# A change to a kernel

A Trainium2 kernel in raw Bass. Each change is traced through the code before it is run; then its result is given, and at the end why.

## The inputs

From the reference program:

~~~python
kernel_name = 'mk_adj_ffn_d1_adj_r2_af7ca8'
~~~

The reference program's inputs, by name, type and shape:

~~~text
x: float32 [16, 512, 128]
adj: int32 [16, 512, 512]
L0_gnn_W: float32 [128, 128]
L0_gnn_a: float32 [1, 256]
L0_ffn_Wr: float32 [128, 8]
L0_ffn_br: float32 [8]
L0_ffn_W1: float32 [8, 128, 256]
L0_ffn_b1: float32 [8, 256]
L0_ffn_W2: float32 [8, 256, 128]
L0_ffn_b2: float32 [8, 128]
L0_ffn_gamma: float32 [128]
L0_ffn_beta: float32 [128]
~~~

## The kernel

This version passes the check below. Parts that the changes do not touch are left out, as marked.

~~~python
from contextlib import ExitStack
import concourse.bass as bass
from concourse import mybir
F32 = mybir.dt.float32
F32R = mybir.dt.float32r
BF16 = mybir.dt.bfloat16
I32 = mybir.dt.int32
U32 = mybir.dt.uint32
ALU = mybir.AluOpType
ACT = mybir.ActivationFunctionType
AX_X = mybir.AxisListType.X
P = 128
MASKED = float(2**53)
ALPHA = 0.2
LN_EPS = 1e-5
CAPACITY_FACTOR = 1.25
TOP_K = 2
def batch_at(half, n):
    h = half + n // 2
    return 2 * h + n % 2, h, n % 2
def gat_moe_kernel(nc, x, adj, gnn_w, gnn_a, w_router, b_router, w1, b1, w2, b2, gamma, beta, out):
    B, N, D = x.shape
    E, _, F = w1.shape
    T = N // P
# ... lines 25 to 28 left out
    assert D == P and N == BANK and T * T == 16 and B % 2 == 0 and B >= 8 and KC == 4
    capacity = float(-(-int(B * N * CAPACITY_FACTOR) // E))
    x_dram = x.rearrange("b (t p) d -> b p t d", t=T)
    out_dram = out.rearrange("b (t p) d -> b p t d", t=T)
    adj_dram = adj.rearrange("b (t p) j -> b p t j", t=T)
    with ExitStack() as ctx:
# ... lines 35 to 38 left out
        def sem(name):
            return ctx.enter_context(nc.semaphore(name))
        x_all = sb("x_all", [P, B, T * D])
        x1_all = sb("x1_all", [P, B, T * D])
        x2t_all = sb("x2t_all", [P, B, N])
# ... lines 44 to 56 left out
        mask = sb("mask", [P, T, N], BF16)
        xnt = sb("xnt", [P, N])
        whx = [sb(f"whx{i}", [P, T, WHX]) for i in range(2)]
        masked_dst = sb("masked_dst", [P, T, N])
        leaky = sb("leaky", [P, T, N])
        logit = sb("logit", [P, T, N])
        prob_t = sb("prob_t", [P, T, N])
# ... lines 64 to 74 left out
        rstd12 = [sb(f"rstd12_{i}", [P, 2, T]) for i in range(2)]
# ... lines 76 to 81 left out
        nb2 = [sb(f"nb2_{i}", [P, T]) for i in range(2)]
# ... lines 83 to 103 left out
        top_w = sb("top_w", [B, 4])
        onehot = sb("onehot", [B, TOP_K, E])
        w_diag = sb("w_diag", [B, B, TOP_K])
        onehot_t = sb("onehot_t", [E, B, TOP_K])
        w_dense_t = sb("w_dense_t", [E, B])
        top_exp = sb("top_exp", [B, 2])
        r_neg = sb("r_neg", [B, 1])
        gate_bc = sb("gate_bc", [P, B * TOP_K])
        b1_sel = sb("b1_sel", [P, FC, B * TOP_K])
        b2_rows = sb("b2_rows", [B, D])
        b2_spread = nc.dram_tensor("b2_spread", [B, D], F32, kind="Internal")
        w1_parts = sb("w1_parts", [P, E, 2, F], F32R)
        w2r = [sb(f"w2r{i}", [P, TOP_K, FC, D]) for i in range(2)]
        w2s = [sb(f"w2s{i}", [P, TOP_K, FC, D]) for i in range(2)]
# ... lines 118 to 124 stand in the diff
            h_exp = early("h_exp", [P, T * D])
            x1_part = early("x1_part", [P, T * D])
        b2_mix = sb("b2_mix", [P, B, D])
        x2t_hi = [sb(f"x2t_hi{i}", [P, N], F32R) for i in range(2)]
        x2t_lo = [sb(f"x2t_lo{i}", [P, N], F32R) for i in range(2)]
        w1_pair = [sb(f"w1_pair{i}", [P, TOP_K, 2, F], F32R) for i in range(2)]
        sb("after_attention", [P, 3 * T * D])
        hidden = [masked_dst, leaky]
        spare = [buf[:].rearrange("p t (u n) -> p (t u) n", u=N // P)[:, q * T:(q + 1) * T, :].rearrange("p t d -> p (t d)")
                 for buf in (logit, prob_t) for q in range(T)]
        zs, zn, out_sb, zg = spare[0:2], spare[2:4], spare[4:6], spare[6]
        banks = psum("banks", [P, 8, BANK])
        tr_ps = banks[:, 0, :]
        dst_ps = banks[:, 1, :]
# ... lines 139 to 149 left out
        s_adj = [sem("adj_loaded0"), sem("adj_loaded1")]
# ... lines 151 to 161 left out
        s_n2 = sem("norm2_bias")
# ... lines 163 to 166 left out
        s_wh = sem("whx_ready")
        s_dst = sem("dst_in_psum")
        s_mask = sem("mask_ready")
        s_md = sem("masked_dst_ready")
        s_shift = sem("row_shift_chain")
        s_leaky = sem("leaky_ready")
        s_logit = sem("logit_ready")
        s_lt = sem("logits_transposed")
        s_prob = sem("probs_ready")
        s_av = sem("attended")
        s_inv = sem("inverse_sums_ready")
        s_hatt = sem("h_att_ready")
        s_hexp = sem("h_exp_ready")
        s_x1 = sem("x1_ready")
# ... lines 181 to 188 stand in the diff
        s_rps = sem("router_psum")
        s_rdve = sem("router_vector")
        s_ract = sem("router_scalar")
        s_idx = sem("top_idx_ready")
        s_b2_row = sem("b2_rows_ready")
        s_b2_out = sem("b2_rows_spread")
        s_b2mix = [sem("b2_mix_loaded0"), sem("b2_mix_loaded1")]
        s_n2e = sem("norm2_end_chain")
        s_pick = [sem("first_w1_copied0"), sem("first_w1_copied1")]
        s_x1b = sem("x1b_ready")
        s_x2e = sem("x2_end_vector_tiles")
        s_x2ea = sem("x2_end_scalar_tiles")
        s_w1raw = sem("w1_raw_loaded")
# ... lines 202 to 226 left out
        def pipeline(engine, step, first, last, lead, lag):
            lo = first + lead + (first + lead) % 2
            hi = last - lag + 1
            hi -= hi % 2
            for i in range(first, lo):
                step(0, i)
            with engine.Fori(lo // 2, hi // 2) as half:
                step(half, 0)
                step(half, 1)
            for i in range(hi, last + 1):
                step(0, i)
        def in_range(half, n, last=B - 1):
            return not isinstance(half, int) or 0 <= 2 * half + n <= last
        s_met = {e.engine: sem(f"waits_met_{name}") for name, e in
                 (("sync", nc.sync), ("gpsimd", nc.gpsimd), ("vector", nc.vector), ("scalar", nc.scalar), ("tensor", nc.tensor))}
        router_steps = {}
# ... lines 243 to 249 stand in the diff
        B2_FIRST = 4
        def past(half, b, k):
            return not isinstance(half, int) or b >= k
        def waits_met(engine):
            engine.sem_inc(s_met[engine.engine], 1)
        def wait_x2(engine, half, b):
            if isinstance(half, int) and b >= END:
                engine.wait_ge(s_x2e, 2 if b == END else 2 + T)
                if b == END:
                    if engine.engine == nc.sync.engine:
# ... lines 260 to 269 stand in the diff
            def load_rows(half, n):
                b, h, par = batch_at(half, n)
                if past(half, b, 2):
                    sp.wait_ge(s_xt_ps, b - 1)
                    waits_met(sp)
                    sp.wait_ge(s_bn1, PAIRS * (b - 1))
                    waits_met(sp)
                sp.dma_start(x_rows[par][:], x_dram[b]).then_inc(s_xr[par], 16)
            def load_x(half, n):
                b, h, par = batch_at(half, n)
                if past(half, b, 2):
# ... lines 281 to 292 stand in the diff
                waits_met(sp)
                sp.wait_ge(s_x1, 2 * b + 2)
                waits_met(sp)
                sp.dma_start(x_all[:, b, :], x2s[par][:]).then_inc(s_x2k[par], 16)
            sp.dma_start(gnn_w_sb[:], gnn_w).then_inc(s_gw, 16)
            sp.dma_start(a_src[:], gnn_a[0:1, 0:D].rearrange("a d -> d a")).then_inc(s_gw, 16)
# ... lines 299 to 307 stand in the diff
            load_x(0, 1)
            def load_small():
                sp.dma_start(beta_less_one[:], beta.rearrange("(a d) -> a d", a=1).to_broadcast([P, D])).then_inc(s_gb, 16)
                sp.dma_start(gamma_bc[:], gamma.rearrange("(a d) -> a d", a=1).to_broadcast([P, D])).then_inc(s_gb, 16)
                sp.dma_start(wr_sb[:], w_router).then_inc(s_rw, 16)
                sp.dma_start(br_sb[:], b_router.rearrange("(a e) -> a e", a=1).to_broadcast([B, E])).then_inc(s_rw, 16)
# ... lines 314 to 321 stand in the diff
                    load_rows(half, n + 4)
                if in_range(half, n + 3) and past(half, n + 3, 2):
                    load_x(half, n + 3)
            step(0, -1)
            step(0, 0)
            step(0, 1)
            load_small()
            pipeline(sp, step, 2, LAST, LEAD + FIRST - 2, LAG)
            for b in range(B - 3, B):
                keep_x2(0, b)
            def load_w1(b):
                par = b % 2
                if b >= 2:
# ... lines 335 to 346 left out
            sp.wait_ge(s_x2t_ps, B)
            for par in range(2):
                sp.wait_ge(s_x2k[par], 16 * (B // 2))
# ... lines 350 to 365 left out
            for t in range(T):
                sp.wait_ge(s_o_last, t + 1)
                sp.dma_start(out_dram[B - 1, :, t, :], out_sb[1][:, t * D:(t + 1) * D]).then_inc(s_out_last, 16)
            sp.wait_ge(s_out_last, 16 * T)
            sp.wait_ge(s_store[0], 16 * (B // 2))
            sp.wait_ge(s_store[1], 16 * (B // 2 - 1))
        @block.gpsimd
        def _(pool):
            nc.gpsimd.memset(ident[:], 0.0).then_inc(s_ident, 1)
            pool.wait_ge(s_ident, 1)
            nc.gpsimd.affine_select(out=ident[:], in_=ident[:], compare_op=ALU.not_equal, fill=1.0, base=0,
                                    pattern=[[-1, P]], channel_multiplier=1).then_inc(s_const, 1)
            nc.gpsimd.memset(minus_half[:], -0.5).then_inc(s_const, 1)
# ... lines 379 to 384 stand in the diff
                first = in_range(half, n)
                second = in_range(half, n - NORM_LAG, END - 1)
                kinds = slice(0 if first else 1, 2 if second else 1)
                bn, rstd = bn12[par], rstd12[par]
                if past(half, b, 1):
                    pool.wait_ge(s_norm, base)
                if first:
                    if past(half, b, 2):
                        pool.wait_ge(s_wh, T * (b - 1))
                    pool.wait_ge(s_bn1, PAIRS * b + PAIRS)
                if second:
                    b2n = b - NORM_LAG
# ... lines 397 to 404 stand in the diff
                                        ALU.add).then_inc(s_norm, 1)
                if second:
                    nc.gpsimd.tensor_scalar(nm2[:], bn[:, 1, :, 1], -1.0, 0.0, ALU.mult, ALU.add).then_inc(s_n2, 1)
                pool.wait_ge(s_norm, base + 1)
                nc.gpsimd.tensor_tensor(rstd[:, kinds, :], var12[:, kinds, :],
                                        minus_half[:].unsqueeze(1).to_broadcast([P, 2, T])[:, kinds, :],
                                        ALU.pow).then_inc(s_norm, 1)
                if second:
                    pool.wait_ge(s_norm, base + 2)
                    pool.wait_ge(s_n2, 2 * b2n + 1)
                    nc.gpsimd.tensor_tensor(nb2[par][:], nm2[:], rstd[:, 1, :], ALU.mult).then_inc(s_n2, 1)
            def row_shifts(half, n):
                b, h, par = batch_at(half, n)
# ... lines 418 to 422 left out
                waits_met(pool)
                nc.gpsimd.tensor_scalar(src_alpha[:], src, ALPHA, 0.0, ALU.mult, ALU.add).then_inc(s_shift, 1)
                pool.wait_ge(s_md, T * b + T)
                nc.gpsimd.tensor_tensor(z_max[:], src, dst_max[:], ALU.add).then_inc(s_shift, 1)
                pool.wait_ge(s_shift, base + 2)
                waits_met(pool)
                nc.gpsimd.tensor_scalar(z_alpha[:], z_max[:], ALPHA, 0.0, ALU.mult, ALU.add).then_inc(s_shift, 1)
                nc.gpsimd.tensor_scalar(z_pos[:], z_max[:], 0.0, 1.0 - ALPHA, ALU.max, ALU.mult).then_inc(s_shift, 1)
                pool.wait_ge(s_shift, base + 4)
                nc.gpsimd.tensor_tensor(row_max[:], z_pos[:], z_alpha[:], ALU.add).then_inc(s_shift, 1)
# ... lines 433 to 435 left out
            def norm2_before_last():
                pool.wait_ge(s_n2, 2 * END)
                pool.wait_ge(s_mv2, T)
                nc.gpsimd.tensor_scalar(veps2[:], mv2[0][:, :, 1], LN_EPS, 1.0, ALU.add, ALU.mult).then_inc(s_n2e, 1)
                nc.gpsimd.tensor_scalar(nm2[:], mv2[0][:, :, 0], -1.0, 0.0, ALU.mult, ALU.add).then_inc(s_n2e, 1)
                pool.wait_ge(s_n2e, 2)
                nc.gpsimd.tensor_tensor(rstd2[0][:], veps2[:], minus_half[:], ALU.pow).then_inc(s_n2e, 1)
                pool.wait_ge(s_n2e, 3)
                nc.gpsimd.tensor_tensor(nb2_end[:], nm2[:], rstd2[0][:], ALU.mult).then_inc(s_n2e, 1)
            def norm2_last_tile(t):
                if t == 0:
                    pool.wait_ge(s_n2e, 4)
                pool.wait_ge(s_mv2, T + t + 1)
                nc.gpsimd.tensor_scalar(veps2[:, t:t + 1], mv2[1][:, t, 1:2], LN_EPS, 1.0, ALU.add, ALU.mult).then_inc(s_n2e, 1)
                pool.wait_ge(s_n2e, 5 + 2 * t)
                nc.gpsimd.tensor_tensor(rstd2[1][:, t:t + 1], veps2[:, t:t + 1], minus_half[:, t:t + 1],
                                        ALU.pow).then_inc(s_n2e, 1)
            def step(half, n):
                if in_range(half, n + 2, END - 1 + NORM_LAG):
# ... lines 455 to 464 stand in the diff
                norm2_last_tile(t)
            pool.wait_ge(s_gb, 32)
            nc.gpsimd.tensor_scalar(beta_less_one[:], beta_less_one[:], -1.0, 1.0, ALU.add, ALU.mult).then_inc(s_const, 1)
            pool.wait_ge(s_const, 4)
            pool.wait_ge(s_idx, 1)
            e = pool.value_load(top_idx[0:1, 1:2], min_val=0, max_val=E - 1)
            pool.wait_ge(s_w1lo, 2)
            nc.gpsimd.tensor_copy(w1_pair[0][:, 1], w1_parts[:, e]).then_inc(s_pick[1], 1)
            pool.wait_ge(s_b2_row, 1)
            nc.gpsimd.dma_start(b2_spread[:, :], b2_rows[:]).then_inc(s_b2_out, 16)
            pool.wait_ge(s_b2_out, 16)
            for i, part in enumerate((slice(0, B2_FIRST), slice(B2_FIRST, B))):
                nc.gpsimd.dma_start(b2_mix[:, part, :], b2_spread[part, :].rearrange("(a b) d -> a b d", a=1).to_broadcast(
                    [P, part.stop - part.start, D])).then_inc(s_b2mix[i], 16)
            def norm3(half, n):
# ... lines 480 to 486 left out
                waits_met(pool)
                nc.gpsimd.tensor_scalar(veps3[:], mv3[par][:, :, 1], LN_EPS, 1.0, ALU.add, ALU.mult).then_inc(s_pch3, 1)
                nc.gpsimd.tensor_scalar(nm3[:], mv3[par][:, :, 0], -1.0, 0.0, ALU.mult, ALU.add).then_inc(s_pch3, 1)
# ... lines 490 to 492 left out
                nc.gpsimd.tensor_tensor(nb3[par][:], nm3[:], rstd3[par][:], ALU.mult).then_inc(s_pch3, 1)
# ... lines 494 to 496 left out
            pipeline(pool, step2, 0, B - 2, 4, 3)
# ... lines 498 to 500 left out
            for t in range(T):
                pool.wait_ge(s_mv3_last, t + 1)
                nc.gpsimd.tensor_scalar(veps3[:, t:t + 1], mv3[par][:, t, 1:2], LN_EPS, 1.0, ALU.add,
                                        ALU.mult).then_inc(s_pow_last, 1)
# ... lines 505 to 508 left out
        def _(dve):
# ... lines 510 to 518 left out
            def stats1(half, n):
# ... lines 520 to 523 left out
                waits_met(dve)
# ... lines 525 to 527 left out
            def make_mask(half, n):
                b, h, par = batch_at(half, n)
                dve.wait_ge(s_adj[par], 16 * h + 16)
                if past(half, b, 1):
                    dve.wait_ge(s_md, T * b)
                waits_met(dve)
                nc.vector.tensor_scalar(mask[:], adj_sb[par][:], 0.0, -MASKED, ALU.is_le, ALU.mult).then_inc(s_mask, 1)
            def masked_max(half, n, t):
                b, h, par = batch_at(half, n)
                if t == 0:
                    dve.wait_ge(s_mask, b + 1)
# ... lines 539 to 544 left out
                waits_met(dve)
                nc.vector.tensor_tensor_reduce(out=masked_dst[:, t, :], in0=mask[:, t, :], in1=dst_ps, scale=1.0,
                                               scalar=-3e38, op0=ALU.add, op1=ALU.max,
                                               accum_out=dst_max[:, t:t + 1]).then_inc(s_md, 1)
            def logits(half, n, t):
# ... lines 550 to 555 left out
                nc.vector.scalar_tensor_tensor(out=logit[:, t, :], in0=masked_dst[:, t, :],
                                               scalar=shift_pos[:, t:t + 1], in1=leaky[:, t, :],
                                               op0=ALU.add, op1=ALU.max).then_inc(s_logit, 1)
# ... lines 559 to 564 left out
            def residual_pos(half, n):
                b, h, par = batch_at(half, n)
                dve.wait_ge(s_x[par], 16 * h + 16)
                if past(half, b, 1):
                    dve.wait_ge(s_x1, 2 * b)
                dve.wait_ge(s_hatt, T * b + T)
                waits_met(dve)
                nc.vector.scalar_tensor_tensor(out=x1_part[:], in0=h_att[:].rearrange("p t d -> p (t d)"), scalar=0.0,
                                               in1=x_all[:, b, :], op0=ALU.max, op1=ALU.add).then_inc(s_x1, 1)
            def residual_neg(half, n):
                b, h, par = batch_at(half, n)
                dve.wait_ge(s_hexp, b + 1)
                dve.wait_ge(s_x1, 2 * b + 1)
                waits_met(dve)
                nc.vector.scalar_tensor_tensor(out=x1_all[:, b, :], in0=h_exp[:], scalar=1.0, in1=x1_part[:],
                                               op0=ALU.min, op1=ALU.add).then_inc(s_x1, 1)
            def aggregate2(half, b, par):
                dve.wait_ge(s_bn2e, T)
                for t in range(T):
                    nc.vector.bn_aggr(mv2[par][:, t, :], bn2[:, t, :]).then_inc(s_mv2, 1)
            def stats2(half, n):
                b, h, par = batch_at(half, n)
                dve.wait_ge(s_x1, 2 * b + 2)
                if past(half, b, 2):
                    dve.wait_ge(s_n2, 2 * (b - 1))
                waits_met(dve)
                for t in range(0, T, 2):
                    nc.vector.bn_stats(bn12[1 - par][:, 1, t:t + 2, :].rearrange("p t k -> p (t k)"),
                                       x1_all[:, b, t * D:(t + 2) * D].rearrange("p (t d) -> p d t", t=2)).then_inc(s_bn2, 1)
            def stats2_before_last():
# ... lines 595 to 612 stand in the diff
                dve.wait_ge(s_n2e, 3)
                for t in range(1, T, 2):
                    tile = slice(t * D, (t + 1) * D)
                    nc.vector.tensor_scalar(x2s[0][:, tile], x1_all[:, END, tile], mv2[0][:, t, 0:1], rstd2[0][:, t:t + 1],
                                            ALU.subtract, ALU.mult).then_inc(s_x2e, 1)
            def scale_x2_last(t):
                tile = slice(t * D, (t + 1) * D)
                if t == 0:
                    dve.wait_ge(s_x2t_ps, END)
                    dve.wait_ge(s_x2k[1], 16 * (END // 2))
                dve.wait_ge(s_n2e, 6 + 2 * t)
                nc.vector.tensor_scalar(x2s[1][:, tile], x1_all[:, B - 1, tile], mv2[1][:, t, 0:1], rstd2[1][:, t:t + 1],
                                        ALU.subtract, ALU.mult).then_inc(s_x2e, 1)
            def split_w1_lo(part):
                es = slice(part * E // 2, (part + 1) * E // 2)
                dve.wait_ge(s_w1hi, part + 1)
                nc.vector.tensor_tensor(w1_parts[:, es, 1, :], w1_parts[:, es, 1, :].bitcast(F32),
                                        w1_parts[:, es, 0, :].bitcast(F32), ALU.subtract).then_inc(s_w1lo, 1)
            def step(half, n):
                if in_range(half, n):
                    masked_max(half, n, 2)
                if in_range(half, n - 2, B - 2):
                    residual_pos(half, n - 2)
                if in_range(half, n):
                    masked_max(half, n, 3)
                if in_range(half, n - 2, B - 2):
                    residual_neg(half, n - 2)
                if in_range(half, n - 2, END - 1):
                    stats2(half, n - 2)
                if in_range(half, n + 3):
# ... lines 643 to 650 stand in the diff
                    invert_sums(half, n - 1)
                if in_range(half, n):
                    logits(half, n, 1)
                if in_range(half, n):
                    logits(half, n, 2)
                if in_range(half, n + 1):
                    masked_max(half, n + 1, 0)
                if in_range(half, n + 1):
                    masked_max(half, n + 1, 1)
                if in_range(half, n):
                    logits(half, n, 3)
            stats1(0, 0)
            stats1(0, 1)
            make_mask(0, 0)
# ... lines 665 to 667 left out
            step(0, 0)
            split_w1_lo(0)
            step(0, 1)
            split_w1_lo(1)
            pipeline(dve, step, 2, B - 2, LEAD + FIRST - 2, (B - 1) - (LAST + 1 - LAG))
# ... lines 673 to 685 left out
            def residual_pos_tile(t):
                b, tile = B - 1, slice(t * D, (t + 1) * D)
# ... lines 688 to 690 left out
                nc.vector.scalar_tensor_tensor(out=x1_part[:, tile], in0=h_att[:, t, :], scalar=0.0,
                                               in1=x_all[:, b, tile], op0=ALU.max, op1=ALU.add).then_inc(s_x1, 1)
            def residual_neg_tile(t):
                b, tile = B - 1, slice(t * D, (t + 1) * D)
                dve.wait_ge(s_hexp, b + t + 1)
                dve.wait_ge(s_x1, 2 * b + 2 * t + 1)
                nc.vector.scalar_tensor_tensor(out=x1_all[:, b, tile], in0=h_exp[:, tile], scalar=1.0,
                                               in1=x1_part[:, tile], op0=ALU.min, op1=ALU.add).then_inc(s_x1, 1)
            def stats_tile(t):
                b, tile = B - 1, slice(t * D, (t + 1) * D)
                dve.wait_ge(s_x1, 2 * b + 2 * t + 2)
                if t == 0:
                    dve.wait_ge(s_mv2, T)
                nc.vector.bn_stats(bn2[:, t, :], x1_all[:, b, tile]).then_inc(s_bn2e, 1)
            def aggregate_tile(t):
                dve.wait_ge(s_bn2e, T + t + 1)
                nc.vector.bn_aggr(mv2[1][:, t, :], bn2[:, t, :]).then_inc(s_mv2, 1)
# ... lines 708 to 714 stand in the diff
            invert_sums(0, B - 2)
            logits(0, B - 1, 1)
            logits(0, B - 1, 2)
            residual_pos(0, B - 2)
            logits(0, B - 1, 3)
            residual_neg(0, B - 2)
            stats2_before_last()
# ... lines 722 to 728 stand in the diff
            aggregate_tile(0)
            invert_tile(2)
            residual_pos_tile(1)
            residual_neg_tile(1)
            stats_tile(1)
            aggregate_tile(1)
            invert_tile(3)
            residual_pos_tile(2)
            residual_neg_tile(2)
            scale_x2_before_last()
            stats_tile(2)
            aggregate_tile(2)
            residual_pos_tile(3)
# ... lines 742 to 751 left out
            def row_softmax(src, dst, s, n_act):
                link(nc.vector.reduce_max(s[:, 0:1], src, AX_X))
                link(nc.vector.tensor_scalar(s[:, 1:2], s[:, 0:1], -1.0, None, ALU.mult))
                dve.wait_ge(s_ract, n_act)
                link(nc.vector.reciprocal(s[:, 3:4], s[:, 2:3]))
                link(nc.vector.tensor_scalar(dst, r_exp[:], s[:, 3:4], None, ALU.mult))
# ... lines 758 to 762 left out
            link(nc.vector.scalar_tensor_tensor(out=r_logit[:], in0=r_ps[0:B, 0:E], scalar=1.0 / N, in1=br_sb[:],
                                                op0=ALU.mult, op1=ALU.add))
            link(nc.vector.reduce_max(r_s1[:, 0:1], r_logit[:], AX_X))
            link(nc.vector.tensor_scalar(r_s1[:, 1:2], r_s1[:, 0:1], -1.0, None, ALU.mult))
# ... lines 767 to 770 left out
            link(nc.vector.tensor_scalar(r_weight[:], r_exp[:], r_s1[:, 3:4], None, ALU.mult))
# ... lines 772 to 774 left out
            link(nc.vector.tensor_scalar(r_scale[:], r_scale[:], capacity / N, 1.0, ALU.mult, ALU.min))
            link(nc.vector.tensor_tensor(r_scaled[:], r_weight[:], r_scale[:], ALU.mult))
            link(nc.vector.max(top_val[:], r_scaled[:]))
            nc.vector.max_index(top_idx[:], top_val[:], r_scaled[:]).then_inc(s_idx, 1)
            link(nc.vector.tensor_scalar(r_neg[:], top_val[:, 0:1], -1.0, None, ALU.mult))
# ... lines 780 to 788 left out
            link(nc.vector.tensor_scalar(top_w[:, 0:1], top_exp[:, 1:2], 1.0, r_s2[:, 3:4], ALU.subtract, ALU.mult))
# ... lines 790 to 794 left out
            link(nc.vector.tensor_scalar(top_w[:, 0:1], top_w[:, 1:2], 1.0, None, ALU.add))
            link(nc.vector.reciprocal(top_w[:, 2:3], top_w[:, 0:1]))
            link(nc.vector.tensor_tensor(top_w[:, 3:4], top_w[:, 2:3], top_w[:, 1:2], ALU.mult))
            for k in range(TOP_K):
                link(nc.vector.tensor_scalar(w_diag[:, :, k], ident[0:B, 0:B], top_w[:, 2 + k:3 + k], None, ALU.mult))
# ... lines 800 to 806 left out
            link(nc.vector.tensor_tensor(onehot_t[:], onehot_t[:],
                                         gate_bc[0:E].rearrange("e (b k) -> e b k", k=TOP_K), ALU.mult))
            link(nc.vector.tensor_tensor(w_dense_t[:], onehot_t[:, :, 0], onehot_t[:, :, 1], ALU.add))
# ... lines 810 to 812 left out
            def add_b2(half, n):
# ... lines 814 to 816 left out
                nc.vector.tensor_tensor(x_all[:, b, :].rearrange("p (t d) -> p t d", t=T),
                                        x_all[:, b, :].rearrange("p (t d) -> p t d", t=T),
                                        b2_mix[:, b, :].unsqueeze(1).to_broadcast([P, T, D]), ALU.add).then_inc(s_x2b, 1)
            def add_beta(half, n):
                b, h, par = batch_at(half, n)
                nc.vector.tensor_tensor(x1_all[:, b, :].rearrange("p (t d) -> p t d", t=T),
                                        x1_all[:, b, :].rearrange("p (t d) -> p t d", t=T),
                                        beta_less_one[:].unsqueeze(1).to_broadcast([P, T, D]), ALU.add).then_inc(s_x1b, 1)
            def sum_z(half, n):
# ... lines 826 to 830 left out
                waits_met(dve)
                nc.vector.tensor_tensor(zs[par], y_ps[par], x_all[:, b, :], ALU.add).then_inc(s_z, 1)
            def stats3(half, n):
# ... lines 834 to 837 left out
                waits_met(dve)
                for t in range(T):
                    nc.vector.bn_stats(bn3[:, t, :], zs[par][:, t * D:(t + 1) * D]).then_inc(s_bn3, 1)
            def aggregate3(half, n):
# ... lines 842 to 845 left out
                waits_met(dve)
                for t in range(T):
                    nc.vector.bn_aggr(mv3[par][:, t, :], bn3[:, t, :]).then_inc(s_mv3, 1)
            def scale_gamma(half, n):
# ... lines 850 to 853 left out
                waits_met(dve)
                nc.vector.tensor_tensor(zg.rearrange("p (t d) -> p t d", t=T), zn[par].rearrange("p (t d) -> p t d", t=T),
                                        gamma_bc[:].unsqueeze(1).to_broadcast([P, T, D]), ALU.mult).then_inc(s_zg, 1)
            def finish(half, n):
# ... lines 858 to 862 left out
                waits_met(dve)
                nc.vector.tensor_tensor(out_sb[par], zg, x1_all[:, b, :], ALU.add).then_inc(s_o, 1)
            dve.wait_ge(s_gb, 32)
            for par in range(2):
                dve.wait_ge(s_x2k[par], 16 * (B // 2))
# ... lines 868 to 891 left out
            pipeline(dve, step2, 0, B - 3, 4, 2)
            def gamma_tile(t):
                par, tile = 1, slice(t * D, (t + 1) * D)
                nc.vector.scalar_tensor_tensor(out=zn[par][:, tile], in0=last_y_ps[t], scalar=mv3[par][:, t, 0:1],
                                               in1=gamma_bc[:], op0=ALU.subtract, op1=ALU.mult).then_inc(s_zg_last, 1)
            def out_tile(t):
                b, par, tile = B - 1, 1, slice(t * D, (t + 1) * D)
# ... lines 899 to 903 left out
                nc.vector.scalar_tensor_tensor(out=out_sb[par][:, tile], in0=zn[par][:, tile],
                                               scalar=rstd3[par][:, t:t + 1], in1=x1_all[:, b, tile], op0=ALU.mult,
                                               op1=ALU.add).then_inc(s_o_last, 1)
# ... lines 907 to 939 left out
        def _(act):
# ... lines 941 to 946 left out
            def copy_wh(half, n):
# ... lines 948 to 955 left out
                waits_met(act)
                for t in range(T):
                    nc.scalar.activation(whx[par][:, t, 0:D + 2], wh_ps[:, t, 0:D + 2], ACT.Copy,
                                         scale=rstd12[par][:, 0, t:t + 1]).then_inc(s_wh, 1)
            def leaky_part(half, n, t):
# ... lines 961 to 965 left out
                nc.scalar.activation(leaky[:, t, :], masked_dst[:, t, :], ACT.Identity,
                                     bias=shift_neg[:, t:t + 1], scale=ALPHA).then_inc(s_leaky, 1)
            def normalize(half, n):
                b, h, par = batch_at(half, n)
                act.wait_ge(s_inv, b + 1)
                if past(half, b, 1):
                    act.wait_ge(s_hexp, b)
                    act.wait_ge(s_x1, 2 * b - 1)
                for t in range(T):
                    nc.scalar.activation(h_att[:, t, :], av_ps[:, t, 0:D], ACT.Copy,
                                         scale=inv_sum[:, t:t + 1]).then_inc(s_hatt, 1)
            def exp_h(half, n):
                b, h, par = batch_at(half, n)
                act.wait_ge(s_hatt, T * b + T)
                if past(half, b, 1):
                    act.wait_ge(s_x1, 2 * b)
                nc.scalar.activation(h_exp[:], h_att[:].rearrange("p t d -> p (t d)"), ACT.Exp).then_inc(s_hexp, 1)
            def last_normalize(t):
                b = B - 1
                if t == 0:
                    act.wait_ge(s_hexp, b)
                    act.wait_ge(s_x1, 2 * b)
                act.wait_ge(s_inv, b + t + 1)
                nc.scalar.activation(h_att[:, t, :], last_av_ps[t][:, 0:D], ACT.Copy,
                                     scale=inv_sum[:, t:t + 1]).then_inc(s_hatt, 1)
                act.wait_ge(s_hatt, T * b + t + 1)
                nc.scalar.activation(h_exp[:, t * D:(t + 1) * D], h_att[:, t, :], ACT.Exp).then_inc(s_hexp, 1)
            def probs(half, n, t):
                b, h, par = batch_at(half, n)
                act.wait_ge(s_lt, T * b + t + 1)
# ... lines 996 to 1012 stand in the diff
                from_ps = dst_ps if isinstance(half, int) and b == END else tr_ps
                nc.scalar.activation(x2t_all[:, b, :], from_ps, ACT.Copy,
                                     accum_out=x2_sum[:, bass.ds(b, 1)]).then_inc(s_x2t, 1)
            def split_w1_hi(part):
                es = slice(part * E // 2, (part + 1) * E // 2)
                act.wait_ge(s_w1raw, 16)
                nc.scalar.copy(w1_parts[:, es, 0, :], w1_parts[:, es, 1, :].bitcast(F32)).then_inc(s_w1hi, 1)
# ... lines 1020 to 1027 stand in the diff
                    leaky_part(half, n, 1)
                if in_range(half, n + 1):
                    copy_wh(half, n + 1)
                if in_range(half, n):
                    leaky_part(half, n, 2)
                if in_range(half, n):
                    probs(half, n, 0)
                if in_range(half, n - 3, END - 2):
                    copy_x2t(half, n - 3)
                if in_range(half, n):
                    leaky_part(half, n, 3)
                if in_range(half, n - 1, B - 2):
                    normalize(half, n - 1)
                if in_range(half, n):
                    probs(half, n, 1)
                if in_range(half, n):
                    probs(half, n, 2)
                if in_range(half, n - 1, B - 2):
                    exp_h(half, n - 1)
                if in_range(half, n):
                    probs(half, n, 3)
# ... lines 1049 to 1061 left out
            leaky_part(0, 0, 2)
            probs(0, 0, 0)
            leaky_part(0, 0, 3)
            split_w1_hi(0)
            probs(0, 0, 1)
            probs(0, 0, 2)
            split_w1_hi(1)
            probs(0, 0, 3)
            pipeline(act, step, 1, B - 2, LEAD + FIRST - 1, (B - 1) - (LAST + 1 - LAG))
            def scale_x2_before_last():
                act.wait_ge(s_x2t_ps, END - 1)
                act.wait_ge(s_x2k[0], 16 * (END // 2))
                act.wait_ge(s_n2e, 4)
                for t in range(0, T, 2):
# ... lines 1076 to 1082 stand in the diff
            normalize(0, B - 2)
            probs(0, B - 1, 0)
            leaky_part(0, B - 1, 3)
# ... lines 1086 to 1092 stand in the diff
            copy_x2t(0, B - 4)
            last_normalize(2)
            copy_x2t(0, B - 3)
            last_normalize(3)
            scale_x2_before_last()
            copy_x2t(0, B - 2)
            act.wait_ge(s_mask, B)
            split_hi(0, 0)
            split_hi(0, 1)
            act.wait_ge(s_rdve, router_steps["shifted"])
            nc.scalar.activation(r_exp[:], r_logit[:], ACT.Exp, bias=r_s1[:, 1:2],
                                 accum_out=r_s1[:, 2:3]).then_inc(s_ract, 1)
            act.wait_ge(s_x2t_ps, B)
            nc.scalar.copy(x2t_all[:, B - 1, :], tr_ps).then_inc(s_x2t, 1)
# ... lines 1107 to 1111 left out
            nc.scalar.activation(r_exp[:], r_scaled[:], ACT.Exp, bias=r_neg[:],
                                 accum_out=r_s2[:, 2:3]).then_inc(s_ract, 1)
            nc.scalar.activation(top_exp[:], top_val[:, 0:TOP_K], ACT.Exp, bias=r_neg[:]).then_inc(s_ract, 1)
# ... lines 1115 to 1118 left out
            def norm_z(half, n):
# ... lines 1120 to 1123 left out
                waits_met(act)
                for t in range(T):
                    tile = slice(t * D, (t + 1) * D)
                    nc.scalar.activation(zn[par][:, tile], zs[par][:, tile], ACT.Identity, bias=nb3[par][:, t:t + 1],
                                         scale=rstd3[par][:, t:t + 1]).then_inc(s_zn, 1)
            def apply_gelu(half, n):
# ... lines 1130 to 1132 left out
                for kc in range(KC):
                    k, c = kc // FC, kc % FC
                    act.wait_ge(s_hid_ps, KC * b + kc + 1)
                    nc.scalar.activation(hidden[par][:, kc, :], hid_ps[kc], ACT.Gelu,
                                         bias=b1_sel[:, c, bass.ds(b * TOP_K + k, 1)]).then_inc(s_hid, 1)
            def scale_w2(half, n):
# ... lines 1139 to 1142 left out
                for k in range(TOP_K):
                    nc.scalar.activation(w2s[par][:, k], w2r[par][:, k], ACT.Copy,
                                         scale=gate_bc[:, bass.ds(b * TOP_K + k, 1)]).then_inc(s_w2, 1)
# ... lines 1146 to 1159 left out
            pipeline(act, step2, 0, B - 3, 4, 2)
# ... lines 1161 to 1165 left out
        def _(pe):
            def warm_up(times):
                for _ in range(times):
                    nc.tensor.matmul(lt_ps[0], ones[:], whx[0][:].rearrange("p t n -> p (t n)")[:, 0:N],
# ... lines 1170 to 1198 left out
            def transpose_x2(half, n):
# ... lines 1200 to 1213 left out
                for t in range(T):
                    last = nc.tensor.transpose(into[:, t * P:(t + 1) * P], x2s[par][:, t * D:(t + 1) * D], ident[:])
                last.then_inc(s_x2t_ps, 1)
# ... lines 1217 to 1239 left out
            def step(half, n):
                if in_range(half, n - 3, END - 2):
                    transpose_x2(half, n - 3)
                if in_range(half, n):
                    transpose_logits(half, n, 0)
                if in_range(half, n + 1):
                    spread_dst(half, n + 1)
                if in_range(half, n):
                    transpose_logits(half, n, 1)
                if in_range(half, n):
                    transpose_logits(half, n, 2)
                if in_range(half, n + 2):
                    transpose_x(half, n + 2)
                if in_range(half, n):
                    attend(half, n, 0)
                if in_range(half, n):
                    transpose_logits(half, n, 3)
                if in_range(half, n):
                    attend(half, n, 1)
                if in_range(half, n):
                    attend(half, n, 2)
                if in_range(half, n + 2):
                    project(half, n + 2)
                if in_range(half, n):
                    attend(half, n, 3)
# ... lines 1265 to 1289 left out
            pipeline(pe, step, 1, B - 2, LEAD + FIRST - 1, (B - 1) - (LAST + 1 - LAG))
# ... lines 1291 to 1308 left out
            for t in range(T):
                pe.wait_ge(s_x2e, 2 + t + 1)
                last = nc.tensor.matmul(r_ps[:, 64:65], x2s[(B - 1) % 2][:, t * D:(t + 1) * D], ones[:, 0:1],
# ... lines 1312 to 1340 left out
            def hidden_part(half, n, between=(None,) * KC):
# ... lines 1342 to 1346 left out
                for kc in range(KC):
# ... lines 1348 to 1352 left out
                    columns = slice(c * P, (c + 1) * P)
# ... lines 1354 to 1396 left out
            pipeline(pe, step2, 0, B - 3, 4, 0)
# ... lines 1398 to 1420 left out
~~~

## The check

Each version is built for the chip and then run in the instruction-level simulator with its race detector on. The run must end, and the outputs must be finite and agree with the reference within bounds. A version can fail by a data race, a semaphore race, a deadlock, NaN or inf, wrong values, a read of memory that it has not written, or a refusal by the build. The simulator fills memory that was never written with NaN and refuses most reads of bytes that still belong to an earlier tile.

## Change 1, to the kernel above

~~~diff
--- before.py
+++ after.py
@@ -118,7 +118,7 @@
         with ExitStack() as attention:
             def early(name, shape, dt=F32):
                 return attention.enter_context(nc.sbuf_tensor(name, shape, dt))
-            adj_sb = [early(f"adj_sb{i}", [P, T, N], I32) for i in range(2)]
+            adj_sb = [early(f"adj_sb{i}", [P, T, N], BF16) for i in range(2)]
             x_rows = [early(f"x_rows{i}", [P, T, D]) for i in range(2)]
             x2s = [early(f"x2s{i}", [P, T * D]) for i in range(2)]
             h_att = early("h_att", [P, T, D])
@@ -181,8 +181,7 @@
         s_bn2 = sem("bn2_stats")
         s_bn2e = sem("bn2_end_stats")
         s_mv2 = sem("mean_var2")
-        s_x2v = sem("x2_vector_tiles")
-        s_x2a = sem("x2_scalar_tiles")
+        s_x2 = sem("x2_ready")
         s_x2t_ps = sem("x2_transposed")
         s_x2t = sem("x2t_ready")
         s_x2k = [sem("x2_kept0"), sem("x2_kept1")]
@@ -243,7 +242,6 @@
         FIRST, LAST = -4, 16
         LEAD, LAG = 10, 5
         END = B - 2
-        V = 1
         NORM_LAG = 5
         PAIRS = T // 2
         WARM = (0, 4, 4, 8)
@@ -260,10 +258,7 @@
                         waits_met(engine)
                     engine.wait_ge(s_x2ea, 2)
             else:
-                engine.wait_ge(s_x2v, V * b + V)
-                if engine.engine == nc.sync.engine:
-                    waits_met(engine)
-                engine.wait_ge(s_x2a, (T - V) * (b + 1))
+                engine.wait_ge(s_x2, T * b + T)
         block = ctx.enter_context(nc.Block())
         @block.sync
         def _(sp):
@@ -281,12 +276,6 @@
                     sp.wait_ge(s_x[par], 16 * h)
                     waits_met(sp)
                 sp.dma_start(x_all[:, b, :].rearrange("p (t d) -> p t d", t=T), x_dram[b]).then_inc(s_x[par], 16)
-            def load_adj(half, n):
-                b, h, par = batch_at(half, n)
-                if past(half, b, 2):
-                    sp.wait_ge(s_mask, b - 1)
-                    waits_met(sp)
-                sp.dma_start(adj_sb[par][:], adj_dram[b]).then_inc(s_adj[par], 16)
             def keep_x2(half, n):
                 b, h, par = batch_at(half, n)
                 wait_x2(sp, half, b)
@@ -299,9 +288,7 @@
             sp.dma_start(a_dst[:], gnn_a[0:1, D:2 * D].rearrange("a d -> d a")).then_inc(s_gw, 16)
             load_rows(0, 0)
             load_rows(0, 1)
-            load_adj(0, 0)
             load_rows(0, 2)
-            load_adj(0, 1)
             load_rows(0, 3)
             sp.dma_start(w1_parts[:, :, 1, :].bitcast(F32), w1.rearrange("e p f -> p e f")).then_inc(s_w1raw, 16)
             load_x(0, 0)
@@ -314,8 +301,6 @@
                 sp.dma_start(b1_sb[:], b1).then_inc(s_rw, 16)
                 sp.dma_start(b2_sb[:], b2).then_inc(s_rw, 16)
             def step(half, n):
-                if in_range(half, n + 3) and past(half, n + 3, 2):
-                    load_adj(half, n + 3)
                 if in_range(half, n - 3, END - 2):
                     keep_x2(half, n - 3)
                 if in_range(half, n + 4) and past(half, n + 4, 4):
@@ -379,6 +364,25 @@
             nc.gpsimd.iota(expert_iota[:], pattern=[[1, E]], base=0, channel_multiplier=0,
                            allow_small_or_imprecise_dtypes=True).then_inc(s_const, 1)
             pool.wait_ge(s_const, 3)
+            def load_adj(half, n):
+                b, h, par = batch_at(half, n)
+                if past(half, b, 2):
+                    pool.wait_ge(s_mask, b - 1)
+                    waits_met(pool)
+                nc.gpsimd.dma_start(adj_sb[par][:], adj_dram[b]).then_inc(s_adj[par], 16)
+            def scale_x2(half, n):
+                b, h, par = batch_at(half, n)
+                if past(half, b, 2):
+                    pool.wait_ge(s_x2t_ps, b - 1)
+                    waits_met(pool)
+                    pool.wait_ge(s_x2k[par], 16 * h)
+                pool.wait_ge(s_x1, 2 * b + 2)
+                pool.wait_ge(s_n2, 3 * b + 3)
+                waits_met(pool)
+                for t in range(T):
+                    tile = slice(t * D, (t + 1) * D)
+                    nc.gpsimd.tensor_scalar(x2s[par][:, tile], x1_all[:, b, tile], rstd12[1 - par][:, 1, t:t + 1],
+                                            nb2[1 - par][:, t:t + 1], ALU.mult, ALU.add).then_inc(s_x2, 1)
             def norms(half, n):
                 b, h, par = batch_at(half, n)
                 base = 2 * b
@@ -397,8 +401,7 @@
                     if past(half, b2n, 1):
                         pool.wait_ge(s_n2, 2 * b2n)
                     if past(half, b2n, 2):
-                        pool.wait_ge(s_x2v, V * (b2n - 1))
-                        pool.wait_ge(s_x2a, (T - V) * (b2n - 1))
+                        pool.wait_ge(s_x2, T * (b2n - 1))
                     pool.wait_ge(s_bn2, PAIRS * b2n + PAIRS)
                 waits_met(pool)
                 nc.gpsimd.tensor_scalar(var12[:, kinds, :], bn[:, kinds, :, 2], 1.0 / D, LN_EPS, ALU.mult,
@@ -455,10 +458,18 @@
                     norms(half, n + 2)
                 if in_range(half, n):
                     row_shifts(half, n)
+                if in_range(half, n - 3, END - 1):
+                    scale_x2(half, n - 3)
+                if in_range(half, n + 3):
+                    load_adj(half, n + 3)
+            load_adj(0, 0)
+            load_adj(0, 1)
             norms(0, 0)
             norms(0, 1)
+            load_adj(0, 2)
             row_shifts(0, 0)
             norms(0, 2)
+            load_adj(0, 3)
             pipeline(pool, step, 1, LAST, LEAD + FIRST - 1, LAG)
             norm2_before_last()
             for t in range(T):
@@ -595,18 +606,6 @@
                 dve.wait_ge(s_x1, 2 * END + 2)
                 for t in range(T):
                     nc.vector.bn_stats(bn2[:, t, :], x1_all[:, END, t * D:(t + 1) * D]).then_inc(s_bn2e, 1)
-            def scale_x2(half, n):
-                b, h, par = batch_at(half, n)
-                if past(half, b, 2):
-                    dve.wait_ge(s_x2t_ps, b - 1)
-                    dve.wait_ge(s_x2k[par], 16 * h)
-                dve.wait_ge(s_n2, 2 * b + 2)
-                waits_met(dve)
-                for t in range(V):
-                    tile = slice(t * D, (t + 1) * D)
-                    nc.vector.tensor_scalar(x2s[par][:, tile], x1_all[:, b, t * D:(t + 1) * D],
-                                            rstd12[1 - par][:, 1, t:t + 1], nb2[1 - par][:, t:t + 1], ALU.mult,
-                                            ALU.add).then_inc(s_x2v, 1)
             def scale_x2_before_last():
                 dve.wait_ge(s_x2t_ps, END - 1)
                 dve.wait_ge(s_x2k[0], 16 * (END // 2))
@@ -643,8 +642,6 @@
                     stats1(half, n + 3)
                 if in_range(half, n + 1):
                     make_mask(half, n + 1)
-                if in_range(half, n - 3, END - 1):
-                    scale_x2(half, n - 3)
                 if in_range(half, n):
                     logits(half, n, 0)
                 if in_range(half, n - 1, B - 2):
@@ -708,7 +705,6 @@
             masked_max(0, B - 1, 2)
             masked_max(0, B - 1, 3)
             residual_pos(0, B - 3)
-            scale_x2(0, B - 4)
             residual_neg(0, B - 3)
             stats2(0, B - 3)
             logits(0, B - 1, 0)
@@ -722,7 +718,6 @@
             aggregate2(0, END, 0)
             invert_tile(0)
             invert_tile(1)
-            scale_x2(0, B - 3)
             residual_pos_tile(0)
             residual_neg_tile(0)
             stats_tile(0)
@@ -996,17 +991,6 @@
                 if past(half, b, 1):
                     act.wait_ge(s_av, T * (b - 1) + t + 1)
                 nc.scalar.activation(prob_t[:, t, :], lt_ps[t % 2], ACT.Exp).then_inc(s_prob, 1)
-            def scale_x2(half, n):
-                b, h, par = batch_at(half, n)
-                if past(half, b, 2):
-                    act.wait_ge(s_x2t_ps, b - 1)
-                    act.wait_ge(s_x2k[par], 16 * h)
-                act.wait_ge(s_x1, 2 * b + 2)
-                act.wait_ge(s_n2, 2 * b + 2)
-                waits_met(act)
-                for t in range(V, T):
-                    nc.scalar.activation(x2s[par][:, t * D:(t + 1) * D], x1_all[:, b, t * D:(t + 1) * D], ACT.Identity,
-                                         bias=nb2[1 - par][:, t:t + 1], scale=rstd12[1 - par][:, 1, t:t + 1]).then_inc(s_x2a, 1)
             def copy_x2t(half, n):
                 b, h, par = batch_at(half, n)
                 act.wait_ge(s_x2t_ps, b + 1)
@@ -1020,8 +1004,6 @@
             def step(half, n):
                 if in_range(half, n + 1):
                     copy_xnt(half, n + 1)
-                if in_range(half, n - 3, END - 1):
-                    scale_x2(half, n - 3)
                 if in_range(half, n):
                     leaky_part(half, n, 0)
                 if in_range(half, n):
@@ -1076,7 +1058,6 @@
                     tile = slice(t * D, (t + 1) * D)
                     nc.scalar.activation(x2s[0][:, tile], x1_all[:, END, tile], ACT.Identity, bias=nb2_end[:, t:t + 1],
                                          scale=rstd2[0][:, t:t + 1]).then_inc(s_x2ea, 1)
-            scale_x2(0, B - 4)
             leaky_part(0, B - 1, 0)
             leaky_part(0, B - 1, 1)
             leaky_part(0, B - 1, 2)
@@ -1086,7 +1067,6 @@
             exp_h(0, B - 2)
             probs(0, B - 1, 1)
             probs(0, B - 1, 2)
-            scale_x2(0, B - 3)
             last_normalize(0)
             probs(0, B - 1, 3)
             last_normalize(1)
~~~

### Trace

**Step 1. The diff, hunk by hunk.**
- `adj_sb` goes from I32 to BF16, shape `[P, T, N]`, two buffers.
- Semaphores `s_x2v` and `s_x2a` become one, `s_x2`; the constant `V` goes.
- The `else` branch of `wait_x2` waits on `s_x2` at `T * b + T`.
- `load_adj` leaves the sync queue and becomes a GpSimd DMA from `adj_dram` into `adj_sb`, raising `s_adj[par]` by 16.
- `scale_x2` leaves Vector and Scalar. A GpSimd version reads `x1_all`, `rstd12` and `nb2`, writes `x2s`, and waits on `s_x2t_ps`, `s_x2k`, `s_x1` and `s_n2`.
- `norms` guards reuse of its outputs with `s_x2` at `T * (b2n - 1)`.
- The Pool step gains `scale_x2(half, n - 3)` and `load_adj(half, n + 3)`. The prologue gains loads 0 to 3.
- The Vector and Scalar steps and tails lose their `scale_x2` calls, those for B-4 and B-3 included.

**Step 2. Element type of `adj_sb`.** Is a DMA from `adj` into BF16 legal? If `adj` is int32, as the old buffer suggests, this is a cast, and the Trainium skill's DMA page ties casts to the GpSimd queue. The new issuer is `nc.gpsimd.dma_start`, so the engine fits. The reader is `tensor_scalar(mask[:], adj_sb[par][:], 0.0, -MASKED, ALU.is_le, ALU.mult)`. It compares with zero, and 0 and 1 are exact in BF16. The DMA covers the whole buffer before that read. The two buffers shrink from 8 KiB to 4 KiB per partition each, so space only falls.

**Step 3. `load_adj`, first trips.** Loads 0 and 1 wait on nothing beyond `s_const`. Load 2 waits for `s_mask` >= 1, which is `make_mask(0, 0)`. That mask waits for `s_adj[0]` >= 16 and sits in the Vector prologue, after `stats1(0, 0)` and `stats1(0, 1)`. Load 3 waits for `s_mask` >= 2. Mask 1 stands in Vector step 0 after `masked_max` tiles 2 and 3 of batch 0.

Could load 3 wait on something that Pool issues later? Mask 1 needs `s_md` >= 4 and `s_adj[1]` >= 16. `s_md` needs the projections of batch 0, whose scaling by `rstd12` uses norms 0, already issued; `s_adj[1]` needs load 1, already issued. Norms 0 to 2 and `row_shifts(0, 0)` all precede load 3 in the Pool queue. No printed wait closes a circle here.

**Step 4. `load_adj` in the steps.** In Pool step n the load is for batch n+3 and waits for `s_mask` >= n+2, meaning mask n+1. Vector makes mask n+1 in its own step n, after `masked_max` of batch n. At n=1 this is load 4 on `s_mask` >= 3. The buffer of batch 4 was read by mask 2, the third mask, so the wait guards exactly the old reader. The parity semaphores have one transfer in flight each: mask 2 itself waited for the second load on `s_adj[0]`.

**Step 5. Count of `s_n2`.** The new Pool code waits `pool.wait_ge(s_n2, 3 * b + 3)`. How many increments does one batch give? In `norms`, under `if second:`, `nm2` does `.then_inc(s_n2, 1)` and `nb2[par]` does `.then_inc(s_n2, 1)`. That is two.

Does any printed line imply a third? Between the two stands `pool.wait_ge(s_n2, 2 * b2n + 1)`, and entry for the next batch waits `2 * b2n`. `stats2` waits `2 * (b - 1)`, `norm2_before_last` waits `2 * END`, and both removed versions of `scale_x2` waited `2 * b + 2`. All agree on two per batch. The variance op increments `s_norm`, not `s_n2`, and the new version adds no increment of `s_n2`.

**Step 6. Run the Pool queue to that wait.** `pipeline(pool, step, 1, LAST, LEAD + FIRST - 1, LAG)` has lead 5. Thus `lo = 1 + 5 + (1 + 5) % 2 = 6`, and n = 1 to 5 are static trips.
- n=1: `norms(3)`, `row_shifts(1)`, no scale since n-3 is negative, load 4.
- n=2: `norms(4)`, `row_shifts(2)`, no scale, load 5.
- n=3: `norms(5)`. With `NORM_LAG = 5`, b2n is 0, so this is the first `second` pass. `s_n2` goes from 0 to 2. Then comes `row_shifts(3)`, then `scale_x2(0, 0)`.

In `scale_x2` with b=0, `past(half, b, 2)` is false. The wait `s_x1` >= 2 is met, since `stats2` of batch 0 waited for it before `s_bn2` rose. The next wait is `s_n2` >= 3, while the value is 2.

**Step 7. Can the third count come from elsewhere?** The next increments come from b2n = 1, inside `norms` of batch 6. Pool step 4 issues that, on the same queue, behind the blocked wait. GpSimd is the engine that produces `nm2` and `nb2` in the printed code, and a wait holds everything after it on that queue. So the wait depends on an instruction behind itself, and nothing can meet it. A steady trip would be worse: at b=5, 18 is asked and 12 stands.

**Step 8. What follows the stop.** `s_x2` stays at 0. Sync's `keep_x2` for batch 0 waits `T * b + T = 4` and never issues. Tensor's `transpose_x2`, whose body is partly left out, has no `x2s` to read. Load 6 of the adjacency sits behind the wait at n=3, so mask 6 never comes, and Vector and Scalar stop in turn.

**Step 9. The other places, briefly.** Is the Pool operand set legal? `x1_all`, `rstd12`, `nb2` and `x2s` are all SBUF, and the scalars are `[P, 1]` columns. No PSUM is touched. The index parity `1 - par` fits `norms` of batch b+5, whose par is the opposite one. In the `s_x2` reuse guard, `T * (b2n - 1)` asks for batch b2n-2 scaled, the last reader of that slot. Pool issued that earlier, at step n-2, so it adds no circle.

The removed tail calls for B-4 and B-3 are covered by Pool steps up to n-3 = END-1 = B-3. The smaller early region moves the overlay of later buffers, but that phase lies beyond the stop.

**Step 10. Weighing.** The one certain fault is step 6: batch 0 asks for three increments where two exist, with the remaining producers queued behind the wait. It holds on every schedule. No race or stale read was found in the part that runs before it; overlay questions come later. The forecast is a hang on the Pool queue at the first `scale_x2`, reported as a deadlock.

Verdict before the run: it deadlocks (chance of passing: 2 in 100).

### Result

The version deadlocked.

~~~text
DeadlockException: Deadlock detected!
simulate(): machine quiescent with 5 timeline(s) still parked — deadlock:
  Core 0: PL waits for an instruction of its own.
  The program has branches, so an instruction said to be still to come may never run.
  Core 0: PL is stuck at I-1433 (EventSemaphore, just before kernel.py:384): norm2_bias (Sem117) is 2 and must be >= 3. PL I-1448 (TensorScalarPtr, kernel.py:410) would add 1, but comes 11 instructions after this wait, on the same engine; 17 more instructions would add to it.
  Core 0: DVE is stuck at I-2368 (EventSemaphore, just before kernel.py:557): dst_in_psum (Sem123) is 4 and must be >= 5. PE I-4857 (Matmult, kernel.py:1176) would add 1, but comes 14 instructions after I-4841, where PE is stuck; 7 more instructions would add to it.
  Core 0: ACT is stuck at I-3716 (EventSemaphore, just before kernel.py:993): logits_transposed (Sem129) is 12 and must be >= 13. PE I-4851 (Matmult, kernel.py:1203) would add 1, but comes 9 instructions after I-4841, where PE is stuck; 35 more instructions would add to it.
  Core 0: SP is stuck at I-104 (EventSemaphore, just before kernel.py:285): x2_ready (Sem139) is 0 and must be >= 4. PL I-1434 (TensorScalarPtr, kernel.py:384) would add 1, but comes 1 instruction after I-1433, where PL is stuck; 39 more instructions would add to it.
  Core 0: PE is stuck at I-4841 (EventSemaphore, just before kernel.py:1195): x2_ready (Sem139) is 0 and must be >= 4. PL I-1434 (TensorScalarPtr, kernel.py:384) would add 1, but comes 1 instruction after I-1433, where PL is stuck; 39 more instructions would add to it.
~~~

## Trying a fix

Steps 5 and 6 found it. PL sits at I-1433 with norm2_bias (`s_n2`) at 2 where >= 3 is asked, by `3 * b + 3` in the Pool `scale_x2`. Its producer I-1448 stands 11 instructions later on the same engine. The target must be `2 * b + 2`.

~~~diff
--- before.py
+++ after.py
@@ -378,5 +378,5 @@
                     pool.wait_ge(s_x2k[par], 16 * h)
                 pool.wait_ge(s_x1, 2 * b + 2)
-                pool.wait_ge(s_n2, 3 * b + 3)
+                pool.wait_ge(s_n2, 2 * b + 2)
                 waits_met(pool)
                 for t in range(T):
~~~

At step n, `norms(n + 2)` brings `s_n2` to exactly `2 * b + 2` for b = n-3 before `scale_x2(n - 3)` waits, in static and looped trips alike. The other new waits name earlier batches or work that does not need later Pool instructions. The open risk is the smaller early region: `x2t_lo` likely now lies over `x2s`, and `x2t_hi` over `x_rows`, while some guards are left out. That keeps the chance moderate. Chance of passing: 70 in 100.

The patched version failed with a data race.

~~~text
RaceCondition: Single-core race (core 0)
WRITE(x2t_lo0) without proper synchronization with prior op READ(x2s0) that updates x2_kept0 to 128, but this WRITE only waited on x2_kept0 >= 112. The prior op is SDMA packets on HWDGE queue of SP (qSPDynamicHW) engines 0,1,2,3,4,5,6,7,8,9,10,11,12,13,14,15 (#56 on engine 0).
Prior Instruction I-293 :  SP DMACopy out=[dt.float32@x_all_set+7168:[[8192, 128], [1, 512]]] in=[dt.float32@x2s0_set:[[512, 128], [1, 512]]] queue=qSPDynamicHW mode=Copy oob_is_err=True cce_op=AluOpType.bypass single_packet=False ant_dge_precooked=False  update:S[x2_kept0]+=16
Current Instruction I-3054 : DVE TensorTensor wait:S[x2t_high_part_ready]>=1 out=[dt.float32r@x2t_lo0_set:[[512, 128], [1, 512]]] in=[dt.float32@x2t_all_set:[[8192, 128], [1, 512]], dt.float32@x2t_hi0_set:[[512, 128], [1, 512]]] op=AluOpType.subtract  update:S[x2t_low_part_ready]++1
~~~

### A second try, on top of the first

The first fault is gone: the run now gets past `scale_x2`, and the overlay that step 9 put off shows. I-3054 on DVE writes `x2t_lo0` after only `x2_kept0` >= 112, while I-293 still reads `x2s0` and brings that count to 128. With T = 4 and N = 512, BF16 cut `adj_sb` from 16 KiB to 8 KiB per partition. Before the change, `b2_mix` (8 KiB), `x2t_hi` and `x2t_lo` (4 KiB each) filled exactly the `adj_sb` space. Now `x2t_hi` falls on `x_rows`, `x2t_lo` on `x2s`, and `w1_pair` on `h_att`, `h_exp` and `x1_part`. A wait before `x2t_lo0` would mend one pair only, and `x2s[1]` is still filled for batch B-1. Holding the freed 8 KiB after `adj_sb` puts all later buffers back at their old offsets, with the BF16 cast kept.

~~~diff
--- before.py
+++ after.py
@@ -120,4 +120,5 @@
                 return attention.enter_context(nc.sbuf_tensor(name, shape, dt))
             adj_sb = [early(f"adj_sb{i}", [P, T, N], BF16) for i in range(2)]
+            early("split_room", [P, 2 * T, N], BF16)
             x_rows = [early(f"x_rows{i}", [P, T, D]) for i in range(2)]
             x2s = [early(f"x2s{i}", [P, T * D]) for i in range(2)]
~~~

The two BF16 buffers plus `2 * T * N * 2` bytes make 16 KiB again, so `x2t_hi` and `x2t_lo` fall on bytes no attention instruction touches, and `w1_pair` returns to `x_rows` and `x2s`. The space total equals the starting kernel's. New overlap: `b2_mix` now covers both `adj_sb` buffers, but its DMA comes after the router, hence after the last mask. A left-out guard at the end that the Pool `scale_x2` upset remains possible. Chance of passing: 86 in 100.

The patched version passed the check.

The run confirms the wait and the held 8 KiB together; the first try showed that the wait alone ends the deadlock, and the patched version was not run on a chip. The patch cures both faults and adds no wait. It gives up the space that BF16 freed. The race message proves the overlap of `x2t_lo0` and `x2s0`; the other overlaps follow from sizes and order, that of `w1_pair` with the width `F` likely 256, and no run tested them singly.

## Why change 1 failed

The rule for the deadlock comes from the code's arithmetic and the message: a wait must not need an increment queued behind itself on its own engine. Before the change Vector and Scalar waited for `2 * b + 2`, and the producer stood on Pool, which was free to go on.

The race has its own rule: where two buffers share bytes, every access of the earlier one to those bytes must be ordered before the first write of the later one to them. Before the change the low half of the split lay over `adj_sb`, and the bytes of `x2s` went to a later buffer. The change moved the offsets and left the guards, so the last `keep_x2` read from `x2s[0]` was not covered. By the Trainium skill's DMA page, it is the full completion count of a transfer that shows it has finished.

A chip would hang on the first fault too: the skill pages make the GpSimd queue strict FIFO and name an unsatisfiable semaphore wait as a cause of hangs. The chip behaviour is not run.

The trace in hindsight. The forecast was right, by the real cause. Steps 5, 6 and 7 decided it. The recount agrees, and at b=5 it gives 12 against 18.

Step 8 is false in "so mask 6 never comes, and Vector and Scalar stop in turn". Vector parks at `s_dst` 4 of 5, which is batch 4, and Scalar at `s_lt` 12 of 13, which is batch 3. Both await PE, itself parked on `s_x2` >= 4, so mask 6 is not what stops them.

Step 2 looked at the freed space as a saving only. Step 9 saw that the overlay moves but left the doubt open; the run of the first try reached it and found a race there. The patched version passed, which settles that loads 0 to 3 of the adjacency close no circle.

To carry over. When a consumer moves onto the engine that produces its inputs, recount the increments per batch of every semaphore it waits on, and check that the increment that meets each wait needs nothing queued behind that wait: one made by the same engine must stand ahead of it in the queue, and one made by another engine must not depend on a later instruction of this one. When a buffer in a reused region changes size, lay out again what later buffers cover, and check their guards against the new neighbours.
